# A change to a kernel

A Trainium2 kernel in raw Bass for eight cores. Each change is traced through the code before it is run; then its result is given, and at the end why.

## The inputs

The reference program's inputs, by name, type and shape, before any split over the cores:

~~~text
L0_attn_hidden_states: float32 [1, 1024, 256]
L0_attn_W_qkvz: float32 [256, 12288]
L0_attn_W_ba: float32 [256, 64]
L0_attn_conv_w: float32 [8192, 4]
L0_attn_dt_bias: float32 [32]
L0_attn_A_log: float32 [32]
L0_attn_norm_weight: float32 [128]
L0_attn_W_out: float32 [4096, 256]
L0_ffn_w_router: float32 [256, 16]
L0_ffn_we1: float32 [16, 256, 128]
L0_ffn_we3: float32 [16, 256, 128]
L0_ffn_we2: float32 [16, 128, 256]
L0_ffn_ws1: float32 [256, 512]
L0_ffn_ws3: float32 [256, 512]
L0_ffn_ws2: float32 [512, 256]
L0_c: float32 [1, 256]
L0_wmod: float32 [256, 1536]
~~~

## The kernel

This version passes the check below. Parts that the changes do not touch are left out, as marked.

~~~python
import numpy as np
import concourse.bass as bass
from concourse import mybir
from contextlib import ExitStack
F32 = mybir.dt.float32
F32R = mybir.dt.float32r
ALU = mybir.AluOpType
ACT = mybir.ActivationFunctionType
AX = mybir.AxisListType
CORES = 8
T, D = 1024, 256
C = 128
NC = T // C
OWN = NC - 1
KT = D // 128
NP = 16
NH = 2 * NP
PW = 768
QCOL, KCOL, VCOL, ZCOL = 0, 128, 256, 512
TAPS = 4
QT = C + TAPS - 1
NE, NS, TOPK = 16, 4, 4
NT = NE + NS
HB = 64
BB = 16
QB = 2 * BB
UG = 8
NU = 2 * NC
SLOTS = 100
PE_SLOTS = {
    "gate_rows": (0,), "decays_turned": (71,), "products_turned": (119,),
    "k": (43, 59), "v0": (69, 73), "nk": (93,), "kk": (100, 102),
    "v1": (122, 136), "qz": (141,), "kq": (146,), "vt": (177, 178, 183, 190),
    "y0": (208, 217), "kt": (209, 234), "u0": (218, 224), "y1": (225, 239), "u1": (237, 242), "z": (245, 270),
    "t": (262, 276), "g": (274, 288, 289, 291), "xo": (292,),
    "gr": (301, 311, 323, 335, 340, 360, 372), "ks": (307, 320, 329, 338, 344, 368, 375), "qs": (379,), "ux": (382,),
    "pu": (387,), "ot": (410,), "wo": (421,),
}
ACT_SLOTS = {
    "exps": (0,), "decay": (57,),
    "round": (36,), "k": (53, 56), "v0": (69, 82), "k_silu": (91,), "k_square": (92,),
    "kk": (113, 114, 115, 116), "v1": (130, 137), "gather": (120,), "qz": (145,), "q_silu": (149,),
    "v0_silu": (146,), "q_square": (150,),
    "v1_silu": (176,), "vt": (184, 186, 187, 194),
    "kt": (218, 219, 234, 238), "xf": (232, 247), "y1": (235, 244), "p": (239, 254), "z": (255, 270), "t": (267, 288),
    "g": (283, 290, 295, 311), "xo": (312,),
    "u": (385,), "o1": (389,), "squares": (393,), "o3": (396,), "ogt": (417,),
}
DVE_SLOTS = {
    "gates": (0,), "residual_gates": (77,), "softplus": (33, 40, 60), "beta": (20,), "products": (83,),
    "tables": (107,),
    "k_conv": (79, 80, 82), "nk": (95, 96, 97),
    "decays": (89, 90, 92, 93), "wl": (111,), "v0_conv": (101, 104, 105), "v1_conv": (134, 137, 149), "z": (99,),
    "substitute": (117, 118, 119, 121, 123, 124, 125, 126, 127, 128, 129, 130, 132, 135, 136, 138, 141, 143, 144,
    146, 148, 150, 151, 153, 155, 156, 157, 158, 162, 163, 164, 166, 167, 168, 169, 170, 172, 173, 174, 175, 176,
    181, 184, 185, 186),
    "q_conv": (142, 145, 147), "kq": (152,), "turn": (191, 194),
    "y0": (202, 206), "u0": (209, 212), "turn_again": (214, 216),
    "st": (298, 303, 310, 322, 339, 361, 371), "r": (300, 308, 315, 331, 354, 365, 378), "o1": (387,), "o2": (388,),
    "acc": (413,),
}
POOL_SLOTS = {
    "split": (86,), "triangle": (91, 92), "mask": (93,), "roots": (187,),
    "place": (188, 189), "scale": (390,),
}
FIRST = ("gate_rows", "decays_turned", "products_turned", "exps", "decay", "gates", "residual_gates", "softplus", "beta",
         "products", "tables")
def order(slots):
    parts = [(n * SLOTS + at, n, i, name, j) for n in range(NP) for i, (name, ats) in enumerate(slots.items())
             if n == 0 or name not in FIRST for j, at in enumerate(ats)]
    return [(n, name, j) for _, n, _, name, j in sorted(parts)]
A_PARTS, I_PARTS = ("k", "v0", "nk", "kk", "v1", "qz", "kq", "vt"), ("y0", "kt", "u0", "y1", "u1", "z", "t", "g", "xo")
A_BANKS, I_BANKS = 2, 3
C_ID = 0
C_MASK = C_ID + 4 * 128
C_ONE = C_MASK + QB
C_ID16 = C_ONE + 1
C_BASE = C_ID16 + BB
C_PLACE = C_BASE + 2 * BB
C_N = C_PLACE + QB
def turns(k):
    return 1 if k < BB // 2 - 1 else 2
def step(k, op, g):
    if k < 0:
        return 0
    g = min(g, turns(k) - 1)
    return 3 * sum(turns(j) for j in range(k)) + turns(k) * op + g + 1
class Count:
    def __init__(self, sem, per):
        self.sem, self.per = sem, per
    def need(self, eng, n, k):
        if n * self.per + k > 0:
            eng.wait_ge(self.sem, n * self.per + k)
def adaln_block(nc, x, valid, w_qkvz, w_ba, conv_w, dt_bias, a_log, norm_w, w_out, w_router, we1, we3, we2,
                ws1, ws3, ws2, c_in, wmod, consts, d_alpha, d_last, out):
    ctx = ExitStack()
    with ctx:
        def sb(name, shape, dtype=F32):
            return ctx.enter_context(nc.sbuf_tensor(name, shape, dtype))
        def sem(name):
            return ctx.enter_context(nc.semaphore(name))
        def counted(name, per):
            return Count(sem(name), per)
        cst = sb("cst", [128, C_N])
        h_hi, h_lo = sb("h_hi", [128, KT, T], F32R), sb("h_lo", [128, KT, T], F32R)
        h_own = sb("h_own", [128, KT, QT])
        w_hi, w_lo = sb("w_hi", [128, KT, 3 * 128], F32R), sb("w_lo", [128, KT, 3 * 128], F32R)
        wq = [sb(f"wq{i}", [128, KT, PW]) for i in range(2)]
        cw = [sb(f"cw{i}", [128, 4, TAPS]) for i in range(2)]
        wo = [sb(f"wo{i}", [128, 2, D]) for i in range(3)]
        xpad = [sb(f"xpad{i}", [128, T + TAPS - 1]) for i in range(3)]
        cacc = [sb(f"cacc{i}", [128, T]) for i in range(3)]
        xq = sb("xq", [128, QT])
        cq = sb("cq", [128, C])
        kT = [sb(f"kT{i}", [128, NC, C]) for i in range(3)]
        qT = [sb(f"qT{i}", [128, C]) for i in range(3)]
        vT = sb("vT", [128, 2, T])
        sq_q = sb("sq_q", [128, C])
        sz = [sb(f"sz{i}", [128, 2, C]) for i in range(3)]
        sq_k = sb("sq_k", [128, NC, C])
        lt = sb("lt", [128, NU, C])
        am = [sb(f"am{i}", [128, NU, C]) for i in range(2)]
        amq = [sb(f"amq{i}", [128, 2, C]) for i in range(3)]
        km = sb("km", [128, NU, C])
        vp = [sb(f"vp{i}", [128, NC, 2, C]) for i in range(2)]
        nb = sb("nb", [128, NU, 2 * BB])
        n16 = sb("n16", [128, NU, BB])
        z = sb("z", [128, NU, BB])
# ... lines 129 to 132 left out
        yc = sb("yc", [128, NU, HB])
        xf = sb("xf", [128, NU, C])
        xo = sb("xo", [128, 2, C])
        gk = [sb(f"gk{i}", [128, NU, C]) for i in range(2)]
# ... lines 137 to 144 left out
        sj = sb("sj", [128, 2, NC])
        wl = [sb(f"wl{i}", [128, 2, NC]) for i in range(2)]
        half = sb("half", [128, 2, NC])
        ss = sb("ss", [128, 4, 2])
# ... lines 149 to 157 left out
        bank = [ctx.enter_context(nc.psum_tensor(f"bank{i}", [128, 512], F32)) for i in range(8)]
        A_RING, I_RING, KSB, GRB, OB = bank[0:2], bank[2:5], bank[5], bank[6], bank[7]
        ident = cst[:, C_ID:C_ID + 128]
        ones = cst[:, C_ONE:C_ONE + 1]
        def bc(ap, shape):
            return ap.broadcast_to(shape)
        flags = {}
        def flag(name):
            if name not in flags:
                flags[name] = sem(name)
            return flags[name]
        steps = {}
        def link(eng, name, ins):
            steps[name] = steps.get(name, 0) + 1
            ins.then_inc(flag(name), 1)
            eng.wait_ge(flag(name), steps[name])
# ... lines 174 to 179 left out
        full = {part: counted(f"{part}_filled", len(PE_SLOTS[part])) for part in A_PARTS + I_PARTS}
# ... lines 181 to 192 left out
        sj_ready = counted("key_factors_ready", 1)
        wl_ready = counted("key_scales_ready", 1)
        rs_ready = counted("roots_ready", 2)
        lt_ready = counted("decay_products_ready", 4)
        kk_copied = counted("key_products_scaled", 4)
        am_ready = counted("triangles_ready", 2)
        amq_ready = counted("query_products_ready", 1)
        km_done = counted("keys_scaled", 4)
        vp_done = counted("values_scaled", 4)
        nb_ready = counted("blocks_gathered", 4)
# ... lines 203 to 217 left out
        drained = {"k": k_copied, "v0": v0_copied, "nk": nk_ready, "kk": kk_copied, "v1": v1_copied, "qz": qz_done,
                   "kq": amq_ready, "vt": vp_done, "y0": yc_ready, "kt": km_done, "u0": xc_added, "y1": y1_done,
                   "u1": p_done, "z": z_done, "t": t_done, "g": g_done, "xo": xo_done}
        banks, before = {}, {}
# ... lines 222 to 226 left out
        def bank_of(n, part, j):
            return banks[n, part, j]
# ... lines 229 to 251 left out
        tmp = [gk[0][:, 2 * i:2 * i + 2, :].rearrange("p a b -> p (a b)") for i in range(NC)]
        alT = km[0:NH, 0:NC, :]
        eT = km[0:NH, NC:2 * NC, :]
        def flat(t):
            return t[:, :, :].rearrange("p a b -> p (a b)")
        BAB, MODB, GATEB = bank[4], bank[5], bank[6]
        e_w1 = [t.rearrange("p (e k h) -> p e k h", k=KT, h=128) for t in (
            xpad[0][:, 0:T], xpad[1][:, 0:T], flat(lt)[:, 0:T], flat(lt)[:, T:2 * T])]
        e_w3 = [t.rearrange("p (e k h) -> p e k h", k=KT, h=128) for t in (
            flat(km)[:, 0:T], flat(km)[:, T:2 * T], xpad[2][:, 0:T], cacc[1][:, 0:T])]
        e_w2 = [flat(am[i]).rearrange("p (e d) -> p e d", d=D) for i in range(2)]
        s_w1 = flat(vT)[:, 0:NS * KT * 128].rearrange("p (e k h) -> p e k h", k=KT, h=128)
# ... lines 264 to 266 left out
        HE, QE = NE // 2, NE // 4
        def expert(t):
            if t < NE:
                return e_w1[t // QE][:, t % QE], e_w3[t // QE][:, t % QE], e_w2[t // HE][:, t % HE]
            return s_w1[:, t - NE], s_w3[:, t - NE], s_w2[:, t - NE]
# ... lines 272 to 283 left out
        def _(sp):
# ... lines 285 to 292 left out
            sp.dma_start(wba_sb, w_ba.rearrange("(k p) m -> p k m", p=128)).then_inc(flag("wba_loaded"), 16)
            sp.dma_start(dtb, bc(dt_bias.unsqueeze(0), [128, NH])).then_inc(flag("gates_loaded"), 16)
            sp.dma_start(alg, bc(a_log.unsqueeze(0), [128, NH])).then_inc(flag("gates_loaded"), 16)
            for i, slot in enumerate((2, 5)):
                sp.dma_start(wgate_sb[:, :, i * D:(i + 1) * D], wm_v[:, :, slot, :]).then_inc(flag("wgate_loaded"), 16)
            sp.dma_start(nw[:, :], norm_w.unsqueeze(1)).then_inc(flag("nw_loaded"), 16)
            def weights(n):
                par = n % 2
                split.need(sp, n - 2, 1)
                full["qz"].need(sp, n - 2, 1)
                sp.dma_start(wq[par][:, :, :], w_v[:, :, n * PW:(n + 1) * PW]).then_inc(w_in[par].sem, 16)
                k_conv.need(sp, n - 2, 1)
                q_conv.need(sp, n - 2, 1)
                v_conv[0].need(sp, n - 2, 1)
                v_conv[1].need(sp, n - 2, 1)
                sp.dma_start(cw[par][:, 0:1, :], cw_v[:, NP + n:NP + n + 1, :]).then_inc(cw_in[par].sem, 16)
                sp.dma_start(cw[par][:, 1:2, :], cw_v[:, n:n + 1, :]).then_inc(cw_in[par].sem, 16)
                sp.dma_start(cw[par][:, 2:4, :], cw_v[:, 2 * (NP + n):2 * (NP + n) + 2, :]).then_inc(cw_in[par].sem, 16)
            def decays(n):
                am_ready.need(sp, n - 1, 2)
                wl_ready.need(sp, n - 1, 1)
                amq_ready.need(sp, n - 1, 1)
                sp.dma_start(lt[:, :, :], bc(al_v[n:n + 1], [128, NU, C])).then_inc(al_in.sem, 16)
            def out_weights(n):
                wo_full.need(sp, n - 3, 1)
                sp.dma_start(wo[n % 3][:, :, :], wo_v[:, 2 * n:2 * n + 2, :]).then_inc(wo_in[n % 3].sem, 16)
# ... lines 319 to 325 left out
            sp.wait_ge(flag("last_in_dram"), 16)
            sp.dma_start(lastb, bc(d_last.rearrange("h c -> (h c)").unsqueeze(0), [128, NH * NC])).then_inc(
                flag("last_spread"), 16)
            sp.wait_ge(flag("decays_in_dram"), 16)
# ... lines 330 to 348 left out
            am_ready.need(sp, NP - 1, 2)
            wl_ready.need(sp, NP - 1, 1)
            amq_ready.need(sp, NP - 1, 1)
            for i in range(4):
# ... lines 353 to 373 left out
        PE = nc.tensor
        @block.tensor
        def _(pe):
# ... lines 377 to 402 left out
            def fill(n, part, j=0):
                held = before[n, part, j]
                if held is not None:
                    read = drained[held[1]]
                    read.need(pe, held[0], (held[2] + 1) * read.per // full[held[1]].per)
                return bank_of(n, part, j)
            def project(b, col, q):
                parts = [(w, h, k) for w, h in ((w_hi, h_hi), (w_hi, h_lo), (w_lo, h_hi)) for k in range(KT)]
                for i, (w, h, k) in enumerate(parts):
                    last = PE.matmul(b[:, :], w[:, k, col - KCOL:col - KCOL + 128], h[:, k, 512 * q:512 * (q + 1)],
                                     start=(i == 0), stop=(i == len(parts) - 1))
                return last
            def blocks(b, at, g, lhs, rhs, rows=(0, QB, HB, HB + QB), shift=0):
                for i in range(UG):
                    u = UG * g + i
                    for p in rows:
                        last = PE.matmul(b[p + shift:p + shift + QB, at + QB * i:at + QB * (i + 1)], lhs(u, p), rhs(u, p),
                                         start=True, stop=True)
                return last
            def block(t):
                return lambda u, p: t[p:p + QB, u, 0:QB]
            def part(n, name, j):
# ... lines 425 to 482 left out
                elif name == "vt":
# ... lines 484 to 489 left out
                    last.then_inc(full["vt"].sem, 1)
                elif name == "y0":
                    if n == 0:
                        pe.wait_ge(flag("tables_ready"), 1)
                    b = fill(n, name, j)
                    am_ready.need(pe, n, 2)
                    turned.need(pe, n, j + 1)
                    blocks(b, 0, j, lambda u, p: a[p:p + QB, u, p:p + QB], block(xc)).then_inc(
                        full["y0"].sem, 1)
                elif name == "kt":
                    b = fill(n, name, j)
                    for i in range(4):
                        last = PE.transpose(b[:, C * i:C * (i + 1)], keys[:, 4 * j + i, :], ident)
                    last.then_inc(full["kt"].sem, 1)
                elif name == "u0":
                    b = fill(n, name, j)
                    yc_ready.need(pe, n, j + 1)
                    blocks(b, 0, j, block(xt), block(yc)).then_inc(
                        full["u0"].sem, 1)
                elif name == "y1":
                    b = fill(n, name, j)
                    xc_added.need(pe, n, j + 1)
                    blocks(b, 0, j, lambda u, p: a[p:p + QB, u, p + QB:p + 2 * QB], block(xc), (0, HB), QB).then_inc(
                        full["y1"].sem, 1)
                elif name == "u1":
                    b = fill(n, name, j)
# ... lines 516 to 519 left out
                elif name == "z":
# ... lines 521 to 523 left out
                    for i in range(UG):
                        u = UG * j + i
                        last = PE.matmul(b[HB:C, HB * i:HB * (i + 1)], a[0:HB, u, HB:C], xf[0:HB, u, 0:HB],
                                         start=True, stop=True)
                    last.then_inc(full["z"].sem, 1)
# ... lines 529 to 537 left out
                elif name == "g":
                    b = fill(n, name, j)
                    km_done.need(pe, n, 4)
                    t_done.need(pe, n, j // 2 + 1)
                    for i in range(4):
                        u = 4 * j + i
                        last = PE.matmul(b[:, C * i:C * (i + 1)], xf[:, u, :], km[:, u, :], start=True, stop=True)
                    last.then_inc(full["g"].sem, 1)
                elif name == "xo":
                    b = fill(n, name)
                    t_done.need(pe, n, 2)
                    for h in range(2):
                        last = PE.transpose(b[:, C * h:C * (h + 1)], xf[:, NC * h + OWN, :], ident)
                    last.then_inc(full["xo"].sem, 1)
                elif name == "gr":
# ... lines 553 to 630 left out
            def down(t):
                pe.wait_ge(flag("hidden_ready"), t + 1)
                if t >= 2:
                    pe.wait_ge(flag("down_added"), t - 1)
                PE.matmul(bank[6 + t % 2][:, 0:D], gT[:, t % 4, :], expert(t)[2], start=True, stop=True).then_inc(
                    flag("down_full"), 1)
# ... lines 637 to 642 left out
        def _(act):
            A = nc.scalar.activation
# ... lines 645 to 647 left out
            for c in range(NC):
                act.wait_ge(flag("rows_turned0"), KT * (c // 4) + 1)
                A(hT[:, 0, C * c:C * (c + 1)], bank[c // 4][:, C * (c % 4):C * (c % 4 + 1)], ACT.Identity,
                  bias=shift[:, 0, c:c + 1], scale=modc[:, 2:3]).then_inc(flag("hT_ready0"), 1)
            act.wait_ge(flag("hT_ready0"), NC)
            A(h_hi[:, 0, :], hT[:, 0, :], ACT.Copy).then_inc(flag("h_rounded"), 1)
            act.wait_ge(flag("hT_ready1"), NC)
            A(h_own[:, :, :], hT[:, :, T - QT:T], ACT.Copy).then_inc(flag("h_split"), 1)
            def group(g):
                return slice(UG * g, UG * (g + 1))
            def units(b, at, p, size, w):
                return b[p:p + size, at:at + UG * w].rearrange("p (u c) -> p u c", u=UG)
            def filled(n, name, j=0):
                full[name].need(act, n, j + 1)
                return bank_of(n, name, j)
            def part(n, name, j):
                if name == "exps":
# ... lines 665 to 668 left out
                    act.wait_ge(flag("b_copied"), 1)
                    A(tmp[7], tmp[5], ACT.Exp, scale=-1.0).then_inc(flag("exp_ready"), 1)
                elif name == "decay":
                    act.wait_ge(flag("g_ready"), 1)
                    A(tmp[3], tmp[4], ACT.Exp, scale=-1.0).then_inc(flag("alpha_ready"), 1)
                elif name == "round":
                    w_in[n % 2].need(act, n // 2, 16)
                    for name in ("k", "v0", "v1"):
                        full[name].need(act, n - 1, 2)
                    split.need(act, n - 1, 1)
                    A(w_hi[:, :, :], wq[n % 2][:, :, KCOL:ZCOL], ACT.Copy).then_inc(hi_ready.sem, 1)
                elif name in ("k", "v0", "v1"):
                    t = ("k", "v0", "v1").index(name)
                    tap, conv, silu, copied = ((0, k_conv, k_silu, k_copied), (2, v_conv[0], v_silu[0], v0_copied),
                                               (3, v_conv[1], v_silu[1], v1_copied))[t]
                    if n == 0:
                        act.wait_ge(flag("pads_cleared"), 1)
                    cw_in[n % 2].need(act, n // 2, 48)
                    conv.need(act, n - 1, conv.per)
                    silu.need(act, n - 1, 1)
                    b = filled(n, name, j)[:, :]
                    A(xpad[t][:, 3 + 512 * j:3 + 512 * (j + 1)], b, ACT.Copy)
                    A(cacc[t][:, 512 * j:512 * (j + 1)], b, ACT.Copy,
                      scale=cw[n % 2][:, tap, TAPS - 1:TAPS]).then_inc(copied.sem, 1)
                elif name == "k_silu":
                    ks_full.need(act, n - 3, 2 * OWN)
                    k_conv.need(act, n, 1)
                    A(kT[n % 3][:, :, :].rearrange("p a b -> p (a b)"), cacc[0][:, :], ACT.Silu).then_inc(k_silu.sem, 1)
                elif name == "k_square":
                    k_silu.need(act, n, 1)
                    full["nk"].need(act, n - 1, 1)
                    A(sq_k[:, :, :], kT[n % 3][:, :, :], ACT.Square).then_inc(sqk_ready.sem, 1)
                elif name == "kk":
                    sj_ready.need(act, n, 1)
                    if n == 1:
                        act.wait_ge(flag("gate_rows"), 1)
                    full["z"].need(act, n - 2, 2)
                    q, h = j // 2, j % 2
                    b = filled(n, name, q)
                    for i in range(4):
                        c = 4 * q + i
                        last = A(am[n % 2][:, NC * h + c, :], b[:, C * i:C * (i + 1)], ACT.Copy, scale=sj[:, h, c:c + 1])
                    last.then_inc(kk_copied.sem, 1)
                elif name == "gather":
                    am_ready.need(act, n, 2)
                    start.need(act, n - 1, 2)
                    for lo in range(0, 128, 2 * BB):
                        A(nb[lo:lo + 2 * BB, :, :], am[n % 2][lo:lo + 2 * BB, :, lo:lo + 2 * BB], ACT.Copy).then_inc(
                            nb_ready.sem, 1)
                elif name == "qz":
                    b = filled(n, name)
                    q_conv.need(act, n - 1, 1)
                    q_silu.need(act, n - 1, 1)
                    A(xq[:, :], b[:, 0:QT], ACT.Copy)
                    A(cq[:, :], b[:, TAPS - 1:QT], ACT.Copy, scale=cw[n % 2][:, 1, TAPS - 1:TAPS])
                    o2_ready.need(act, n - 3, 1)
                    A(sz[n % 3][:, :, :].rearrange("p a b -> p (a b)"), b[:, 256:512], ACT.Silu).then_inc(qz_done.sem, 1)
                elif name == "q_silu":
                    qs_full.need(act, n - 3, 1)
                    q_conv.need(act, n, 1)
                    A(qT[n % 3][:, :], cq[:, :], ACT.Silu).then_inc(q_silu.sem, 1)
                elif name == "q_square":
                    q_silu.need(act, n, 1)
                    full["kq"].need(act, n - 1, 1)
                    A(sq_q[:, :], qT[n % 3][:, :], ACT.Square).then_inc(sqq_ready.sem, 1)
                elif name in ("v0_silu", "v1_silu"):
                    h = ("v0_silu", "v1_silu").index(name)
                    v_conv[h].need(act, n, 1)
                    full["vt"].need(act, n - 1, 4)
                    A(vT[:, h, :], cacc[1 + h][:, :], ACT.Silu).then_inc(v_silu[h].sem, 1)
                elif name == "vt":
                    rs_ready.need(act, n, 1)
                    if n == 1:
                        act.wait_ge(flag("gates_projected"), 1)
                    r_ready.need(act, n - 2, 2 * OWN)
                    b = filled(n, name, j)
                    for i in range(2):
                        c = 2 * j + i
                        last = A(vp[n % 2][:, c, :, :].rearrange("p a b -> p (a b)"), b[:, 256 * i:256 * (i + 1)], ACT.Copy,
                                 scale=nk[n % 3][:, 3, c:c + 1])
                    last.then_inc(vp_done.sem, 1)
                elif name == "kt":
                    wl_ready.need(act, n, 1)
                    if n == 0:
                        act.wait_ge(flag("tables_ready"), 1)
                    full["g"].need(act, n - 1, 4)
                    q, h = j // 2, j % 2
                    b = filled(n, name, q)
                    for i in range(4):
                        c = 4 * q + i
                        last = A(km[:, NC * h + c, :], b[:, C * i:C * (i + 1)], ACT.Copy, scale=wl[n % 2][:, h, c:c + 1])
                    last.then_inc(km_done.sem, 1)
                elif name == "xf":
                    xc_added.need(act, n, j + 1)
                    full["g"].need(act, n - 1, 4)
                    full["xo"].need(act, n - 1, 1)
                    for p in range(0, C, QB):
                        last = A(xf[p:p + QB, group(j), p:p + QB], xc[p:p + QB, group(j), :], ACT.Copy)
                    last.then_inc(xf_copied.sem, 1)
                elif name == "y1":
                    b = filled(n, name, j)
                    for p in (QB, HB + QB):
                        last = A(yc[p:p + QB, group(j), 0:QB], units(b, 0, p, QB, QB), ACT.Copy, scale=-1.0)
                    last.then_inc(y1_done.sem, 1)
                elif name == "p":
                    b = filled(n, "u1", j)
                    for p in (QB, HB + QB):
                        A(xf[p:p + QB, group(j), p - QB:p], units(b, 0, p, QB, QB), ACT.Copy)
                    xt_turned.need(act, n, j + 1)
                    A(xt[HB + QB:C, group(j), QB:HB], xt[HB + QB:C, group(j), 0:QB], ACT.Copy)
                    A(xt[HB:HB + QB, group(j), QB:HB], units(b, 256, HB, QB, QB), ACT.Copy).then_inc(p_done.sem, 1)
                elif name == "z":
                    b = filled(n, name, j)
                    A(yc[HB:C, group(j), :], units(b, 0, HB, HB, HB), ACT.Copy, scale=-1.0).then_inc(z_done.sem, 1)
                elif name == "t":
                    b = filled(n, name, j)
                    A(xf[HB:C, group(j), 0:HB], units(b, 0, HB, HB, HB), ACT.Copy).then_inc(t_done.sem, 1)
                elif name == "g":
                    gr_full.need(act, n - 2, 2 * OWN)
                    b = filled(n, name, j)
                    A(gk[n % 2][:, 4 * j:4 * j + 4, :].rearrange("p a b -> p (a b)"), b[:, :], ACT.Copy).then_inc(g_done.sem, 1)
                elif name == "xo":
                    xr_full.need(act, n - 1, 1)
                    b = filled(n, name)
                    A(xo[:, :, :].rearrange("p a b -> p (a b)"), b[:, 0:2 * C], ACT.Copy).then_inc(xo_done.sem, 1)
                elif name == "u":
                    xr_full.need(act, n, 1)
                    qs_full.need(act, n, 1)
                    pu_full.need(act, n - 1, 1)
                    ss_ready.need(act, n - 1, 2)
                    A(uu[:, :, :].rearrange("p a b -> p (a b)"), OB[:, 0:256], ACT.Copy).then_inc(u_ready.sem, 1)
                elif name == "o1":
                    pu_full.need(act, n, 1)
                    o2_ready.need(act, n - 1, 1)
                    A(o1[:, :, :].rearrange("p a b -> p (a b)"), OB[:, 0:256], ACT.Copy).then_inc(pu_copied.sem, 1)
                elif name == "squares":
                    o2_ready.need(act, n, 1)
                    f_step.need(act, n - 1, 1)
                    ss_ready.need(act, n - 1, 2)
                    for h in range(2):
                        A(uu[:, h, :], o2[:, h, :], ACT.Square, scale=nk[n % 3][:, 4, 0:1],
                          accum_out=ss[:, 0, h:h + 1]).then_inc(ss_ready.sem, 1)
                elif name == "o3":
                    f_step.need(act, n, 3)
                    ss_ready.need(act, n, 2)
                    for h in range(2):
                        last = A(o2[:, h, :], o2[:, h, :], ACT.Copy, scale=ss[:, 3, h:h + 1])
                    last.then_inc(o3_ready.sem, 1)
                elif name == "ogt":
                    og_full.need(act, n, 1)
                    wo_full.need(act, n - 1, 1)
                    act.wait_ge(flag("nw_ready"), 1)
                    A(ogt[:, :, :].rearrange("p a b -> p (a b)"), OB[:, 0:256], ACT.Copy, scale=nw[:, :]).then_inc(
                        ogt_ready.sem, 1)
            for n, name, j in order(ACT_SLOTS):
                part(n, name, j)
            act.wait_ge(flag("rows_turned1"), 1)
            for k in range(KT):
                A(h2[:, k, :], bank[0][:, 128 * k:128 * (k + 1)], ACT.Identity, bias=modc[:, 4 + k:5 + k],
                  scale=modc[:, 6 + k:7 + k]).then_inc(flag("h2_ready"), 1)
            act.wait_ge(flag("logits_shifted"), 1)
            A(pv[:, 0:NE], lg, ACT.Exp).then_inc(flag("exp_logits"), 1)
# ... lines 831 to 835 left out
        V = nc.vector
        @block.vector
        def _(dve):
            def then(ins):
                link(dve, "dve_step", ins)
# ... lines 841 to 843 left out
            for t in xpad:
                V.memset(t[:, 0:3], 0.0)
            V.memset(xf[0:HB, :, HB:C], 0.0)
            for lo in (0, HB):
                V.memset(xf[lo:lo + QB, :, lo + QB:lo + HB], 0.0)
            V.memset(acc[:, :], 0.0)
            then(V.memset(zero32, 0.0))
            V.tensor_copy(half[:, 0, 0:1], half[:, 0, 1:2]).then_inc(flag("pads_cleared"), 1)
            dve.wait_ge(flag("silu_c"), 1)
            V.tensor_copy(scb, bc(scT.unsqueeze(2), [128, KT, 128])).then_inc(flag("silu_c_spread"), 1)
            dve.wait_ge(flag("x_loaded"), 16)
            for c in range(NC):
# ... lines 856 to 870 left out
            dve.wait_ge(flag("valid_loaded"), 16)
            V.tensor_tensor(shift[:, :, :], bc(modc[:, 0:2].unsqueeze(2), [128, KT, NC]),
                            bc(vld[:, :].unsqueeze(1), [128, KT, NC]), ALU.mult).then_inc(flag("mods_stored"), 1)
            dve.wait_ge(flag("mods_stored"), 1)
            for c in range(NC):
# ... lines 876 to 889 left out
            def by_head(t):
                return t.rearrange("p (c g r) -> p c g r", c=NC, g=NP)
            def table(kind):
                return tab[:, :, kind, :, :]
            def heads_first(t):
                return t.rearrange("p (c g r) -> p g r c", c=NC, g=NP)
            def decay_products(n, q):
                al_in.need(dve, n, 16)
                d = lt[:, 4 * q:4 * q + 4, :].rearrange("p a b -> p (a b)")
                V.tensor_tensor_scan(d, d, cst[:, C_ID:C_ID + 512], 0.0, ALU.mult, ALU.add).then_inc(lt_ready.sem, 1)
            def substitute(n, k, op):
# ... lines 901 to 903 left out
                for g in range(turns(k)):
# ... lines 905 to 915 left out
                    elif op == 1:
                        last = V.tensor_tensor(prod[:, us, 0:w], row_i[:, us, 0:w], bc(n16[:, us, i:i + 1], [128, units, w]),
                                               ALU.mult)
                    else:
                        last = V.tensor_tensor(z[:, us, i:BB], z[:, us, i:BB], prod[:, us, 0:w], ALU.add)
                    last.then_inc(base.sem, 1)
            def group(g):
                return slice(UG * g, UG * (g + 1))
            def filled(n, name, j=0):
                full[name].need(dve, n, j + 1)
                return bank_of(n, name, j)
            def part(n, name, j):
                norms, taps = nk[n % 3], cw[n % 2]
                if name == "gates":
# ... lines 930 to 932 left out
                    then(V.tensor_tensor(aa.rearrange("p (c h) -> p c h", c=NC), aa.rearrange("p (c h) -> p c h", c=NC),
                                         bc(dtb.unsqueeze(1), [128, NC, NH]), ALU.add))
                    then(V.tensor_scalar(neg, aa, -1.0, None, ALU.mult))
                    V.tensor_tensor(neg, aa, neg, ALU.min).then_inc(flag("neg_abs_ready"), 1)
# ... lines 937 to 946 left out
                elif name == "softplus":
# ... lines 948 to 958 left out
                    else:
# ... lines 960 to 962 left out
                        V.tensor_tensor(gg.rearrange("p (c h) -> p c h", c=NC), aa.rearrange("p (c h) -> p c h", c=NC),
                                        bc(tmp[6][:, 0:NH].unsqueeze(1), [128, NC, NH]), ALU.mult).then_inc(flag("g_ready"), 1)
                elif name == "beta":
                    dve.wait_ge(flag("exp_ready"), 3)
# ... lines 967 to 982 left out
                elif name == "tables":
# ... lines 984 to 988 left out
                    V.tensor_copy(table(1), lastb.rearrange("p (g r c) -> p g r c", g=NP, r=2)).then_inc(
                        flag("tables_ready"), 1)
                    dve.wait_ge(flag("tables_ready"), 1)
                    dve.wait_ge(flag("consts_loaded"), 16)
                elif name == "k_conv":
# ... lines 994 to 1000 left out
                elif name == "nk":
                    if j == 0:
                        b = filled(n, name)
                        o3_ready.need(dve, n - 3, 1)
                        rs_ready.need(dve, n - 3, 1)
                        V.tensor_scalar(norms[:, 0, :], b[:, 0:NC], 1e-6, None, ALU.add).then_inc(nk_ready.sem, 1)
                    elif j == 1:
                        nk_ready.need(dve, n, 1)
                        V.reciprocal(norms[:, 2, :], norms[:, 0, :]).then_inc(inv_norm.sem, 1)
                    else:
                        inv_norm.need(dve, n, 1)
                        kk_copied.need(dve, n - 1, 4)
                        wl_ready.need(dve, n - 1, 1)
                        amq_ready.need(dve, n - 1, 1)
                        if n == 0:
                            dve.wait_ge(flag("beta_stored"), 1)
                        V.tensor_tensor(sj[:, :, :], tab[:, n, 2, :, :], bc(norms[:, 2:3, :], [128, 2, NC]),
                                        ALU.mult).then_inc(sj_ready.sem, 1)
                elif name == "decays":
                    decay_products(n, j)
                elif name == "wl":
                    sj_ready.need(dve, n, 1)
                    lt_ready.need(dve, n, 4)
                    km_done.need(dve, n - 2, 4)
                    V.tensor_tensor(wl[n % 2][:, :, :], sj[:, :, :], lt[:, :, C - 1].rearrange("p (h c) -> p h c", h=2),
                                    ALU.mult).then_inc(wl_ready.sem, 1)
                elif name in ("v0_conv", "v1_conv"):
                    h = ("v0_conv", "v1_conv").index(name)
                    (v0_copied, v1_copied)[h].need(dve, n, 2)
                    cw_in[n % 2].need(dve, n // 2, 48)
                    if j:
                        v_tap[h].need(dve, n, j)
                    V.scalar_tensor_tensor(out=cacc[1 + h][:, :], in0=xpad[1 + h][:, j:j + T],
                                           scalar=taps[:, 2 + h, j:j + 1], in1=cacc[1 + h][:, :], op0=ALU.mult,
                                           op1=ALU.add).then_inc((v_tap[h] if j < TAPS - 2 else v_conv[h]).sem, 1)
                elif name == "z":
                    placed.need(dve, n - 1, 2)
                    V.tensor_copy(z[:, :, :], bc(cst[:, C_ID16:C_ID16 + BB].unsqueeze(1), [128, NU, BB])).then_inc(
                        z_ready.sem, 1)
                elif name == "substitute":
                    substitute(n, j // 3, j % 3)
                elif name == "q_conv":
                    qz_done.need(dve, n, 1)
                    cw_in[n % 2].need(dve, n // 2, 48)
                    if j:
                        q_tap.need(dve, n, j)
                    V.scalar_tensor_tensor(out=cq[:, :], in0=xq[:, j:j + C], scalar=taps[:, 1, j:j + 1], in1=cq[:, :],
                                           op0=ALU.mult, op1=ALU.add).then_inc((q_tap if j < TAPS - 2 else q_conv).sem, 1)
                elif name == "kq":
                    b = filled(n, name)
                    pu_full.need(dve, n - 3, 1)
                    V.tensor_scalar(norms[:, 1, 0:1], b[:, C:C + 1], 1e-6, float(C), ALU.add, ALU.mult).then_inc(
                        nq_ready.sem, 1)
                    for h in range(2):
                        last = V.scalar_tensor_tensor(out=amq[n % 3][:, h, :], in0=b[:, 0:C], scalar=sj[:, h, OWN:OWN + 1],
                                                      in1=lt[:, NC * h + OWN, :], op0=ALU.mult, op1=ALU.mult)
                    last.then_inc(amq_ready.sem, 1)
                elif name == "turn":
                    placed.need(dve, n, j + 1)
                    xf_copied.need(dve, n - 1, j + 1)
                    V.transpose(xc[:, group(j), :], xt[:, group(j), 0:QB]).then_inc(turned.sem, 1)
                elif name == "y0":
                    if n == 0:
                        dve.wait_ge(flag("gates_stored"), 1)
                    b = filled(n, name, j)
                    V.tensor_tensor(yc[:, group(j), 0:QB], b[:, 0:UG * QB].rearrange("p (u c) -> p u c", u=UG),
                                    bc(cst[:, C_MASK:C_MASK + QB].unsqueeze(1), [128, UG, QB]),
                                    ALU.mult).then_inc(yc_ready.sem, 1)
                elif name == "u0":
                    b = filled(n, name, j)
                    V.tensor_tensor(xc[:, group(j), :], b[:, 0:UG * QB].rearrange("p (u c) -> p u c", u=UG),
                                    xc[:, group(j), :], ALU.add).then_inc(xc_added.sem, 1)
                elif name == "turn_again":
                    xc_added.need(dve, n, j + 1)
                    V.transpose(xt[:, group(j), 0:QB], xc[:, group(j), :]).then_inc(xt_turned.sem, 1)
                elif name == "r":
                    c = j + 1
                    if c == 1:
                        vp_done.need(dve, n, 4)
                        xr_full.need(dve, n - 1, 1)
                    ks_full.need(dve, n, 2 * c)
                    for h in range(2):
                        V.scalar_tensor_tensor(out=rr[:, h, :], in0=KSB[:, C * h:C * (h + 1)],
                                               scalar=tab[:, n, 0, h, c:c + 1], in1=vp[n % 2][:, c, h, :],
                                               op0=ALU.mult, op1=ALU.add).then_inc(r_ready.sem, 1)
                elif name == "st":
                    c = j
                    gr_full.need(dve, n, 2 * c + 2)
                    for h in range(2):
                        add = GRB[:, C * h:C * (h + 1)]
                        if c == 0:
                            if h == 0:
                                qs_full.need(dve, n - 1, 1)
                            last = V.tensor_copy(st[:, h, :], add)
                        else:
                            last = V.scalar_tensor_tensor(out=st[:, h, :], in0=st[:, h, :], scalar=tab[:, n, 1, h, c:c + 1],
                                                          in1=add, op0=ALU.mult, op1=ALU.add)
                        last.then_inc(st_ready.sem, 1)
                elif name == "o1":
                    pu_copied.need(dve, n, 1)
                    qs_full.need(dve, n, 1)
                    for h in range(2):
                        last = V.scalar_tensor_tensor(out=o1[:, h, :], in0=OB[:, 256 + C * h:256 + C * (h + 1)],
                                                      scalar=tab[:, n, 0, h, OWN:OWN + 1], in1=o1[:, h, :],
                                                      op0=ALU.mult, op1=ALU.subtract)
                    last.then_inc(o1_ready.sem, 1)
                elif name == "o2":
                    o1_ready.need(dve, n, 1)
                    og_full.need(dve, n - 1, 1)
                    qz_done.need(dve, n, 1)
                    V.tensor_tensor(o2[:, :, :], o1[:, :, :], sz[n % 3][:, :, :], ALU.mult).then_inc(o2_ready.sem, 1)
                elif name == "acc":
                    wo_full.need(dve, n, 1)
                    acc_done.need(dve, n - 1, 1)
                    V.tensor_tensor(acc[:, :], OB[:, 256:512], acc[:, :], ALU.add).then_inc(acc_done.sem, 1)
            for n, name, j in order(DVE_SLOTS):
                part(n, name, j)
            acc_done.need(dve, NP - 1, 1)
            dve.wait_ge(flag("own_loaded"), 16)
            then(V.tensor_tensor(acc[:, :], acc[:, :], gate[:, 0, :], ALU.mult))
            then(V.tensor_tensor(acc[:, :], acc[:, :], x_own[:, :], ALU.add))
            then(V.bn_stats(stat[:, 0, :], acc[:, :]))
            V.bn_aggr(mv[:, 0, :], stat[:, 0, :]).then_inc(flag("variances1"), 1)
            dve.wait_ge(flag("variances1"), 1)
            dve.wait_ge(flag("rstd1"), 1)
            V.tensor_scalar(x2, acc[:, :], mv[:, 0, 0:1], rstd[:, 0:1], ALU.subtract, ALU.mult).then_inc(
                flag("rows_normed1"), 1)
            dve.wait_ge(flag("logits_full"), 1)
            then(V.tensor_reduce(row, bank[1][:, 0:NE], AX.X, ALU.max))
            V.tensor_tensor(lg, bank[1][:, 0:NE], bc(row, [128, NE]), ALU.subtract).then_inc(flag("logits_shifted"), 1)
            dve.wait_ge(flag("exp_logits"), 1)
            then(V.tensor_reduce(row, pv[:, 0:NE], AX.X, ALU.add))
            then(V.reciprocal(row, row))
            then(V.tensor_tensor(pv[:, 0:NE], pv[:, 0:NE], bc(row, [128, NE]), ALU.mult))
            then(V.max(top, pv[:, 0:NE]))
            V.memset(pv[:, NE:NE + TOPK], -1.0)
            then(V.memset(top[:, TOPK:8], -1.0))
            then(V.match_replace(rep, top, pv, -2.0))
            then(V.scalar_tensor_tensor(out=lg, in0=rep[:, 0:NE], scalar=-1.5, in1=pv[:, 0:NE], op0=ALU.is_lt,
                                        op1=ALU.mult))
            then(V.tensor_reduce(row, lg, AX.X, ALU.add))
            then(V.reciprocal(row, row))
            then(V.tensor_scalar(row, row, TOPK / (TOPK + 1.0), None, ALU.mult))
            V.memset(acc2[:, :], 0.0)
            V.tensor_tensor(cwt[:, 0:NE], lg, bc(row, [128, NE]), ALU.mult)
            then(V.memset(cwt[:, NE:NT], 1.0 / (TOPK + 1.0)))
            for t in range(NT + 2):
# ... lines 1148 to 1164 left out
        def _(pool):
            P = nc.gpsimd
            pool.wait_ge(flag("pads_cleared"), 1)
            def rstds(part, count):
                pool.wait_ge(flag(f"variances{part}"), 1)
                link(pool, "pool_step", P.tensor_scalar(rstd[:, 0:count], mv[:, 0:count, 1], 1e-5, None, ALU.add))
                P.tensor_tensor(rstd[:, 0:count], rstd[:, 0:count], nhalf[:, 0:count], ALU.pow).then_inc(
                    flag(f"rstd{part}"), 1)
            rstds(0, NC)
            def part(n, name, j):
# ... lines 1175 to 1185 left out
                elif name == "mask":
                    nb_ready.need(pool, n, 4)
                    P.tensor_tensor(nb[:, :, :], nb[:, :, :],
                                    bc(cst[:, C_BASE:C_BASE + 2 * BB].unsqueeze(1), [128, NU, 2 * BB]),
                                    ALU.mult).then_inc(start.sem, 1)
                    start.need(pool, n, 1)
# ... lines 1192 to 1198 left out
                elif name == "place":
                    base.need(pool, n, step(BB - 2, 2, j))
                    full["t"].need(pool, n - 1, j + 1)
                    if n == 0:
                        pool.wait_ge(flag("tables_ready"), 1)
                        pool.wait_ge(flag("gate_rows"), 1)
                    P.tensor_tensor(xt[:, UG * j:UG * (j + 1), 0:QB].rearrange("p u (b c) -> p u b c", c=BB),
                                    bc(z[:, UG * j:UG * (j + 1)].unsqueeze(2), [128, UG, QB // BB, BB]),
                                    bc(cst[:, C_PLACE:C_PLACE + QB].rearrange("p (b c) -> p b c", c=BB).unsqueeze(1),
                                       [128, UG, QB // BB, BB]), ALU.mult).then_inc(placed.sem, 1)
                elif name == "scale":
                    total, t1, t2, t3 = (ss[:, k, :] for k in range(4))
                    ss_ready.need(pool, n, 2)
# ... lines 1212 to 1221 left out
_INS = ["L0_attn_W_qkvz", "L0_attn_W_ba", "L0_attn_conv_w", "L0_attn_dt_bias", "L0_attn_A_log",
        "L0_attn_norm_weight", "L0_attn_W_out", "L0_ffn_w_router", "L0_ffn_we1", "L0_ffn_we3", "L0_ffn_we2",
        "L0_ffn_ws1", "L0_ffn_ws3", "L0_ffn_ws2", "L0_c", "L0_wmod"]
def constants():
    c = np.zeros((128, C_N), np.float32)
    c[:, C_ID:C_ID + 512] = np.tile(np.eye(128), (1, 4))
    r, q = np.arange(128)[:, None] % QB, np.arange(QB)[None, :]
    c[:, C_MASK:C_MASK + QB] = -1.0 * (r // BB > q // BB)
    c[:, C_ONE] = 1.0
    c[:, C_ID16:C_ID16 + BB] = r % BB == q[:, 0:BB]
    c[:, C_BASE:C_BASE + QB] = -1.0 * ((r // BB == q // BB) & (r < q))
    c[:, C_PLACE:C_PLACE + QB] = r // BB == q // BB
    return c
def kernel(**inputs):
# ... lines 1236 to 1239 left out
    args.append(nc.dram_tensor("in_x", (T, D), F32, kind="ExternalInput").ap())
    args.append(nc.dram_tensor("in_valid", (128, NC), F32, kind="ExternalInput").ap())
    for name in _INS:
        a = np.ascontiguousarray(inputs[name])
        shared[f"in_{name}"] = a
        args.append(nc.dram_tensor(f"in_{name}", a.shape, F32, kind="ExternalInput").ap())
    shared["in_constants"] = constants()
    args.append(nc.dram_tensor("in_constants", (128, C_N), F32, kind="ExternalInput").ap())
    args.append(nc.dram_tensor("decays", (NH, NC, C), F32, kind="Internal").ap())
    args.append(nc.dram_tensor("last_decays", (NH, NC), F32, kind="Internal").ap())
    args.append(nc.dram_tensor("out_0", (C, D), F32, kind="ExternalOutput").ap())
# ... lines 1251 to 1260 left out
~~~

## The check

Each version is built for the chip and then run in the instruction-level simulator with its race detector on. The run must end, and the outputs must be finite and agree with the reference within bounds. A version can fail by a data race, a semaphore race, a deadlock, NaN or inf, wrong values, a read of memory that it has not written, or a refusal by the build. The simulator fills memory that was never written with NaN and refuses most reads of bytes that still belong to an earlier tile.

## Change 1, to the kernel above

~~~diff
--- before.py
+++ after.py
@@ -42,7 +42,7 @@
     "kk": (113, 114, 115, 116), "v1": (130, 137), "gather": (120,), "qz": (145,), "q_silu": (149,),
     "v0_silu": (146,), "q_square": (150,),
     "v1_silu": (176,), "vt": (184, 186, 187, 194),
-    "kt": (218, 219, 234, 238), "xf": (232, 247), "y1": (235, 244), "p": (239, 254), "z": (255, 270), "t": (267, 288),
+    "xf": (232, 247), "y1": (235, 244), "p": (239, 254), "z": (255, 270), "t": (267, 288),
     "g": (283, 290, 295, 311), "xo": (312,),
     "u": (385,), "o1": (389,), "squares": (393,), "o3": (396,), "ogt": (417,),
 }
@@ -55,7 +55,7 @@
     146, 148, 150, 151, 153, 155, 156, 157, 158, 162, 163, 164, 166, 167, 168, 169, 170, 172, 173, 174, 175, 176,
     181, 184, 185, 186),
     "q_conv": (142, 145, 147), "kq": (152,), "turn": (191, 194),
-    "y0": (202, 206), "u0": (209, 212), "turn_again": (214, 216),
+    "y0": (202, 206), "u0": (209, 212), "turn_again": (214, 216), "kt": (210, 211, 235, 236),
     "st": (298, 303, 310, 322, 339, 361, 371), "r": (300, 308, 315, 331, 354, 365, 378), "o1": (387,), "o2": (388,),
     "acc": (413,),
 }
@@ -747,17 +747,6 @@
                         last = A(vp[n % 2][:, c, :, :].rearrange("p a b -> p (a b)"), b[:, 256 * i:256 * (i + 1)], ACT.Copy,
                                  scale=nk[n % 3][:, 3, c:c + 1])
                     last.then_inc(vp_done.sem, 1)
-                elif name == "kt":
-                    wl_ready.need(act, n, 1)
-                    if n == 0:
-                        act.wait_ge(flag("tables_ready"), 1)
-                    full["g"].need(act, n - 1, 4)
-                    q, h = j // 2, j % 2
-                    b = filled(n, name, q)
-                    for i in range(4):
-                        c = 4 * q + i
-                        last = A(km[:, NC * h + c, :], b[:, C * i:C * (i + 1)], ACT.Copy, scale=wl[n % 2][:, h, c:c + 1])
-                    last.then_inc(km_done.sem, 1)
                 elif name == "xf":
                     xc_added.need(act, n, j + 1)
                     full["g"].need(act, n - 1, 4)
@@ -1073,6 +1062,16 @@
                 elif name == "turn_again":
                     xc_added.need(dve, n, j + 1)
                     V.transpose(xt[:, group(j), 0:QB], xc[:, group(j), :]).then_inc(xt_turned.sem, 1)
+                elif name == "kt":
+                    wl_ready.need(dve, n, 1)
+                    if n == 0:
+                        dve.wait_ge(flag("tables_ready"), 1)
+                    full["g"].need(dve, n - 1, 4)
+                    q, h = j // 2, j % 2
+                    b = filled(n, name, q)
+                    V.tensor_tensor(km[:, NC * h + 4 * q:NC * h + 4 * q + 4, :], b[:, :].rearrange("p (c f) -> p c f", c=4),
+                                    bc(wl[n % 2][:, h, 4 * q:4 * q + 4].unsqueeze(2), [128, 4, C]),
+                                    ALU.mult).then_inc(km_done.sem, 1)
                 elif name == "r":
                     c = j + 1
                     if c == 1:
~~~

### Trace

1. Hunks in order.
 - `ACT_SLOTS`: loses `"kt": (218, 219, 234, 238)`.
 - `DVE_SLOTS`: gains `"kt": (210, 211, 235, 236)` after `turn_again`.
 - Scalar `part`: loses the `kt` branch (four scaled copies from an I-ring bank into `km`; waits on `wl_ready`, `tables_ready`, `full["g"]`, `full["kt"]`; increment of `km_done`).
 - Vector `part`: gains a `kt` branch with the same waits, one `V.tensor_tensor` over `[128, 4, C]`, and the `km_done` increment.

2. Operands. `b[:, :].rearrange("p (c f) -> p c f", c=4)` views 512 fp32 of one bank as 4 x 128. `wl[n % 2][:, h, 4 * q:4 * q + 4].unsqueeze(2)` is `[128, 4, 1]`, broadcast to `[128, 4, 128]`. The output for h=1, q=1 is `km[:, 12:16, :]`, inside NU = 16. Element (c, f) gets bank column 128c+f times `wl[h, 4q+c]`, which is what the removed loop with `c = 4 * q + i` produced.
 Is the PSUM operand legal? The Trainium skill's PSUM page lets VectorE read PSUM but allows at most one tensor input from it. Here `b` is in PSUM and `wl` in SBUF, so that limit holds. Only one tensor input is in SBUF, and every operand starts at partition 0.

3. Counts. `km_done = counted("keys_scaled", 4)`, in line with `km_done.need(pe, n, 4)`. Each of j = 0..3 increments once, so trip n goes from 4n to 4n+4. At n=0 the values are 1, 2, 3, 4; at n=7, 29 to 32; at n=15, 61 to 64. The only incrementer printed is now the vector queue, in order. `filled(n, name, q)` becomes `full["kt"].need(dve, n, q + 1)`: 2n+1 for j = 0, 1 and 2n+2 for j = 2, 3. PE increments it once per transposed group.

4. Can the scheduled order deadlock around kt0? Times are relative to 100n.
 - PE: y0_0 208, kt0 209, y0_1 217, u0_0 218, u0_1 224, y1_0 225, kt1 234, u1_0 237, y1_1 239, u1_1 242.
 - DVE: y0 202 and 206, u0_0 209, st(n-1, 2) 210, kt0 210, kt1 211, wl(n+1) 211, u0_1 212. Ties at one slot sort by n.
 
 The assignment of banks is left out (lines 222 to 226). If three banks rotate in PE order, u0_1 follows kt0 in its bank, and `fill` asks for `(0 + 1) * 4 // 2` = 2 increments. Those come from DVE 210 and 211, ahead of the vector u0_1 that consumes PE 224.
 DVE u0_0 waits on PE 218, which needs `yc_ready` 1 from DVE 202. The tied st(n-1, 2) waits on gr at PE 323 - 100 = 223, one place before u0_1. That gr belongs to c=2, whose r is at DVE 208. So PE can reach 223 without any `km_done` of this trip, and then DVE proceeds to kt0.

5. Does PE reach 223 otherwise? kt0 takes the bank of g3(n-1), drained at ACT 211; y0_1 takes that of xo(n-1), drained at ACT 212. v1_0(n+1) at PE 222 takes the bank of kk0(n+1) under two-bank rotation, drained by ACT 213 and 214, which need `sj_ready` from DVE 197. None of these wait for the moved work. The bodies of gr and ks are hidden, but their inputs named on DVE (`st` 203, `r` 208) are already issued.

6. Can kt1's group block? DVE reaches 235 after v1_conv(n+1, 0) at 234, which needs `v1_copied` 2 from ACT 237, which needs PE v1_1 at 236. PE before 236: kt1 at 234 needs only u0_0's bank drained (`xc_added` 1, DVE 209), and gr(n-1) at 235 belongs to r at DVE 231. ACT before 237: xf 232 needs `xc_added` 1, and y1_0 235 needs PE 225.
 First PE need of the later increments: u1_1 at 242 in kt1's bank, wanting `km_done` 4. PE 236 is before that, so v1_conv goes, then DVE 235 and 236.
 The substitution steps of n+1 that sit between (DVE 217 onward) rest on ACT gather 220, Pool mask 193 and `placed` from Pool 188 and 189; none waits for kt. At n=15 there is no n+1 work, and the chain is shorter.

7. The write to `km`: who read it last? `g` reads `km[:, u, :]` on PE, and `full["g"].need(dve, n - 1, 4)` precedes the write. PE's g(n-1, 3) is at 191 relative, ahead of kt0 at 209, so the wait is reachable. The new `km` is read after `km_done.need(pe, n, 4)`, so all four pieces are complete.

8. At n=0, `alT` and `eT` alias `km[0:NH]`. Their writers are left out. The new branch keeps `dve.wait_ge(flag("tables_ready"), 1)`, and `tables` reads `lastb`, loaded by DMA after `last_in_dram`. `wl_ready` follows `lt_ready`, which follows `al_in`, loaded from the DRAM decays. Moving the writer to DVE thus keeps both the table chain and the decay-load chain in front of the write.

9. `wl` double buffer: wl(n) is written at DVE 111, and `wl_ready.need(dve, n, 1)` stands before the read, so same-engine read-after-write has a semaphore, as the Trainium skill's VectorE page requires. wl(n+2) overwrites the slot after `km_done.need(dve, n, 4)`. wl(n+1) at 211 comes between kt1 and kt2 but uses the other parity.

10. Waits lost by ACT: `wl_ready`, `tables_ready`, `full["g"]`, `full["kt"]`. Does a later ACT write depend on them?
 - `xf` keeps its own `full["g"]` wait.
 - ACT g at n=0 writes `gk[0]`, which aliases `tmp`; its filled bank comes from PE g after `km_done` 4, hence after DVE's `tables_ready` wait.
 - xf, y1, p and z depend on `xc_added` or PE work behind y0, where PE itself waits on `tables_ready`.
 - gather(1) at 220 and v1(1) at 230 stand before xf, but write `nb`, `xpad[2]`, `cacc[2]`, already written in trip 0. qz(1) at 245 follows xf(0).

 No lost ordering is found.

11. Bank sharing. Could DVE read a kt bank while another engine touches it? PE's next use waits for `km_done` through `drained["kt"]`, and ACT no longer reads that bank. The increment is on the vector instruction itself, so it marks completion. Both halves have finished at count 2q+2 because the fourfold count covers two pieces per bank.

12. Weighing. No certain fault appears. The riskiest access is DVE's read of kt0's bank with u0_1 waiting to reuse it; the order 210, 211 before 212, with `km_done` 2 in `fill`, closes it. Residual doubt lies in the hidden bank assignment and the bodies of gr and ks. The expectation is that this version passes.

Verdict before the run: it passes the check (chance of passing: 89 in 100).

### Result

The version passed the check. It also gave the right result on a Trainium2 chip.

## Why change 1 passed

A near version deadlocked:

~~~text
DeadlockException: Deadlock detected!
simulate(): machine quiescent with 11 timeline(s) still parked — deadlock:
  Core 0: PE waits for DVE, DVE waits for PE.
  Core 0: PE is stuck at I-735 (EventSemaphore, just before kernel.py:419): keys_scaled (Sem155) is 0 and must be >= 2. DVE I-12558 (TensorTensor, kernel.py:1072) would add 1, but comes 6 instructions after I-12547, where DVE is stuck; 63 more instructions would add to it.
  Core 0: DVE is stuck at I-12547 (TensorTensor, kernel.py:1060): u0_filled (Sem120) is 1 and must be >= 2. PE I-767 (Matmult, kernel.py:419) would add 1, but comes 32 instructions after I-735, where PE is stuck; 30 more instructions would add to it.
[cut]
~~~

From that version to this one:

~~~diff
--- before.py
+++ after.py
@@ -56,5 +56,5 @@
     181, 184, 185, 186),
     "q_conv": (142, 145, 147), "kq": (152,), "turn": (191, 194),
-    "y0": (202, 206), "u0": (209, 212), "turn_again": (214, 216), "kt": (218, 219, 234, 238),
+    "y0": (202, 206), "u0": (209, 212), "turn_again": (214, 216), "kt": (210, 211, 235, 236),
     "st": (298, 303, 310, 322, 339, 361, 371), "r": (300, 308, 315, 331, 354, 365, 378), "o1": (387,), "o2": (388,),
     "acc": (413,),
~~~

The weak point is the I-ring bank of `kt` group 0. PE refills it for `u0` group 1, and `fill` first requires (0 + 1) * 4 // 2 = 2 counts of `km_done`. The vector queue runs in program order, and its `u0` entry at 212 waits for that same PE work, so the two `kt` pieces must stand earlier: `"kt": (210, 211, 235, 236)` does that.

The near version had `"kt": (218, 219, 234, 238)`, after 212. Its message shows the cycle in the first trip: PE stuck at I-735 with keys_scaled 0 and >= 2 needed; DVE stuck at I-12547 with u0_filled 1 and >= 2 needed. I-767, 32 instructions on, is the last of the 8 * 4 matmuls of `u0` group 1, and I-12558, a `kt` piece, comes 6 instructions after I-12547.

The second pair holds too. `u1` group 1 at PE 242 needs four counts. DVE 231 waits for `ks` at PE 238 and DVE 234 needs PE 236, both before 242, so 235 and 236 are reached. The deciding rule, a drain must precede its engine's wait on the bank's next fill, comes from the code and the message. The kernel also gave right results on a chip.

The trace in hindsight. The forecast was right, and step 4 decided it: 210 and 211 stand ahead of 212.

Step 6 is false in "gr(n-1) at 235 belongs to r at DVE 231". That gr is c=3, and r for c=3 is at 315 - 100 = 215. The r at 231 is c=4, waiting for `ks` at 338 - 100 = 238; the stated pairing would itself make a cycle. The conclusion survives, though PE must reach 238, not only 236, before DVE gets to 235.

Step 4 rested on left-out lines ("If three banks rotate in PE order"); the near version's wait for 2 at `u0` group 1 bears it out. Step 5 guessed at the hidden gr and ks bodies, and its two-bank rotation is likewise unprinted; the pass settles that no deadlock arises there.

To carry over. When a bank's drain moves to another engine's in-order queue, find the next part that fills that bank and check that every drain piece precedes the new engine's first wait on that part. Include the waits of unrelated entries lying between, each paired by its own index.
